# A change to a kernel

A Trainium2 kernel in raw Bass. Each change is traced through the code before it is run; then its result is given, and at the end why.

## The inputs

From the reference program:

~~~python
kernel_name = 'mk_gps_d2_gnn_r32_1842f0'
~~~

The reference program's inputs, by name, type and shape:

~~~text
x: float32 [625, 1024]
src: int32 [10625]
dst: int32 [10625]
edge_weight: float32 [10625]
L0_gnn_W: float32 [1024, 1024]
L0_mix_gamma1: float32 [1024]
L0_mix_beta1: float32 [1024]
L0_mix_wq: float32 [1024, 16, 64]
L0_mix_wk: float32 [1024, 16, 64]
L0_mix_wv: float32 [1024, 16, 64]
L0_mix_wo: float32 [16, 64, 1024]
L0_mix_w1: float32 [1024, 128]
L0_mix_b1: float32 [128]
L0_mix_w2: float32 [128, 1024]
L0_mix_b2: float32 [1024]
L0_ffn_gate_w: float32 [1024, 8]
L0_ffn_gate_up_w: float32 [8, 1024, 128]
L0_ffn_down_w: float32 [8, 64, 1024]
L1_gnn_rms_w: float32 [1024]
L1_gnn_W_down: float32 [1024, 256]
L1_gnn_Wl: float32 [256, 256]
L1_gnn_Wr: float32 [256, 256]
L1_gnn_att: float32 [4, 64]
L1_gnn_W_up: float32 [256, 1024]
L1_mix_Wq: float32 [1024, 1024]
L1_mix_Wk: float32 [1024, 1024]
L1_mix_Wv: float32 [1024, 1024]
L1_mix_Wo: float32 [1024, 1024]
L1_mix_bo: float32 [1024]
L1_mix_proj: float32 [266, 64]
L1_ffn_gate_w: float32 [16, 1024]
L1_ffn_We1: float32 [16, 511, 1024]
L1_ffn_be1: float32 [16, 511]
L1_ffn_We3: float32 [16, 511, 1024]
L1_ffn_be3: float32 [16, 511]
L1_ffn_We2: float32 [16, 1023, 512]
L1_ffn_be2: float32 [16, 1023]
L1_ffn_Ws1: float32 [1023, 1024]
L1_ffn_bs1: float32 [1023]
L1_ffn_Ws3: float32 [1023, 1024]
L1_ffn_bs3: float32 [1023]
L1_ffn_Ws2: float32 [1023, 1024]
L1_ffn_bs2: float32 [1023]
~~~

## The kernel

This version passes the check below. Parts that the changes do not touch are left out, as marked.

~~~python
from contextlib import ExitStack
import concourse.bass as bass
from concourse import mybir
F32 = mybir.dt.float32
BF16 = mybir.dt.bfloat16
F32R = mybir.dt.float32r
F16 = mybir.dt.float16
I32 = mybir.dt.int32
ACT = mybir.ActivationFunctionType
ALU = mybir.AluOpType
AX = mybir.AxisListType
P = 128
N = 625
T = 5
R = N // T
D = 1024
K = D // P
HALF = 512
# ... lines 19 to 22 left out
GH, GD = 4, 64
HID = GH * GD
NE0, FF0 = 8, 64
# ... lines 26 to 32 stand in the diff
TOKEN_PIECES = ((0, 313), (313, 312))
class Steps:
    def __init__(self, sem):
        self.sem, self.n = sem, 0
# ... lines 37 to 40 left out
class Router:
    def __init__(self, sb, scope, name, ne):
        self.p = sb(name + "_p", [R, T, ne], scope=scope)
        self.left = sb(name + "_left", [R, T, ne], scope=scope)
# ... lines 45 to 68 left out
class Weights:
# ... lines 70 to 74 left out
    def issue(self, sp, until=None):
        while self.issued < (len(self.sources) if until is None else until):
            n, src = self.issued, self.sources[self.issued]
            slot = self.slot_of[n]
            if self.loads(slot, n):
                last = max(m for m in range(n) if self.slot_of[m] == slot)
                if last >= len(self.freed):
                    break
                sp.wait_ge(*self.freed[last])
            sp.dma_start(self.ring[:, slot, 0:src.shape[1]], src).then_inc(self.loaded[slot], 16)
            self.issued += 1
    def free(self, sem, value):
        self.freed.append((sem, value))
# ... lines 88 to 94 left out
def gps_kernel(nc, a, out):
    ctx = ExitStack()
    with ctx:
        def sem(name):
            return ctx.enter_context(nc.semaphore(name))
        def sb(name, shape, dt=F32, scope=ctx):
            return scope.enter_context(nc.sbuf_tensor(name, shape, dt))
# ... lines 102 to 116 left out
        ident = sb("ident", [P, P])
        ones = sb("ones", [P, P])
        res = sb("res", [R, T, D])
# ... lines 120 to 126 left out
        banks = [ctx.enter_context(nc.psum_tensor(f"bank{i}", [P, HALF], F32)) for i in range(8)]
        d_filled, d_emptied = sem("d_filled"), sem("d_emptied")
# ... lines 129 to 180 left out
        def dve_add_to_res(v, beside=None):
            for n, (t, cols, bank) in enumerate(rows_tiles(v)):
                v.tensor_tensor(res[:, t, cols], bank, res[:, t, cols], ALU.add).then_inc(d_emptied, 1)
# ... lines 184 to 187 left out
        def dve_layer_norm(v, src, dst, eps, halves_done=False):
# ... lines 189 to 216 left out
        def evac_transposes(eng, ring, parity, dst, put, chunks=K, scaled=False):
            for k in range(parity, chunks, 2):
                bank = ring.consume(eng)
                put(dst[:, k, 0:4 * R], bank[:, 0:4 * R], k).then_inc(ring.emptied, 1)
# ... lines 221 to 273 left out
        def pe_gemm_rows(pe, act_t, halves=2, chunks=K, beside=None, before=None):
# ... lines 275 to 288 left out
        def pe_gemm_cols(pe, act_t, halves=2, chunks=K, ring=dring, beside=None):
# ... lines 290 to 312 left out
        def rows_tiles(v, halves=2):
# ... lines 314 to 316 left out
        def cols_tiles(eng, halves=2, ring=dring):
# ... lines 318 to 369 left out
        added = [sem("added_0"), sem("added_1")]
# ... lines 371 to 386 left out
        with nc.Block() as block:
            @block.tensor
            def _(pe):
# ... lines 390 to 410 left out
                def beside(n):
                    turn_next(n)
                    turn_norm(n)
                pe_gemm_rows(pe, xn_t, before=wait_tile, beside=beside)
# ... lines 415 to 456 left out
            def _(pool):
# ... lines 458 to 466 left out
                pool.iota(spare_row.bitcast(I32), [[1, 1]], base=N * N, channel_multiplier=1).then_inc(spare_set, 1)
                pool.wait_ge(tables_clear, 32)
                for b in range(EB):
# ... lines 470 to 476 left out
                    if b >= 2:
                        pool.wait_ge(added[b % 2], 16 * (b // 2))
                    pool.indirect_dma_start(
                        out=tables_d[b % 2], out_offset=bass.IndirectOffsetOnAxis(ap=edge_at[:, b:b + 1], axis=0),
                        in_=edge_sums[:, b, :], in_offset=None, compute_op=ALU.add).then_inc(added[b % 2], 16)
# ... lines 482 to 486 left out
                pool.wait_ge(added[0], 16 * ((EB + 1) // 2))
                pool.wait_ge(added[1], 16 * (EB // 2))
# ... lines 489 to 501 left out
            def dve_ids(v):
# ... lines 503 to 507 left out
                halves = "p (k c) -> p k c"
# ... lines 509 to 625 left out
            def _(s):
# ... lines 627 to 637 left out
                s.dma_start(ints[0:R, 3 * P:3 * P + EB], a["dst"]).then_inc(ints_in, 16)
# ... lines 639 to 693 left out
        def spare(name, shape, scope=None):
# ... lines 695 to 715 left out
        def pe_logits(pe, act_t, gate, ne, before=None):
# ... lines 717 to 724 left out
        def dve_top2(v, r, ne, call):
# ... lines 726 to 739 left out
            left = r.p
            for n in range(2):
# ... lines 742 to 746 left out
                if n == 0:
                    step(v.scalar_tensor_tensor(out=r.left[:], in0=r.hot[:, 0, :, :], scalar=-4.0, in1=r.p[:],
                                                op0=ALU.mult, op1=ALU.add))
                    left = r.left
# ... lines 751 to 816 left out
        def logits_of(v, first):
# ... lines 818 to 824 left out
            v.tensor_reduce(
                logit[:, first:first + GB, :].rearrange("r b h -> r (b h)"),
                lrelu.rearrange("r b (h d) -> r (b h) d", d=GD), AX.X, ALU.add).then_inc(logits_made, 1)
# ... lines 828 to 894 left out
        def add_up(v, t):
            after(v, dve_step)
            for h in range(2):
                cols = slice(h * HALF, (h + 1) * HALF)
                v.tensor_tensor(res[:, t, cols], dring.consume(v)[0:R, :], res[:, t, cols], ALU.add).then_inc(d_emptied, 1)
# ... lines 900 to 906 left out
        with nc.Block() as block:
            @block.tensor
            def _(pe):
# ... lines 910 to 1047 left out
                pe.transpose(bank[0:HEADS, 0:R], hmax[:], ident[0:R, 0:R]).then_inc(d_filled, 1)
# ... lines 1049 to 1153 left out
            def _(pool):
                pool_rank(pool, router, NE0, rank_made)
                pool.memset(no_edge[:], NO_EDGE).then_inc(fills_set, 1)
                for t in range(T):
                    pool.wait_ge(normed.sem, LN_MLP + t + 1)
                    pool.dma_start(res[:, t, :], a["x"][tok(t), :], accum_op=ALU.add).then_inc(x_added[t], 16)
# ... lines 1160 to 1179 left out
            def _(v):
                dve_layer_norm(v, res, kp, 1e-6, halves_done=True)
                def add_agg(n):
                    h, t = agg_order[n]
                    half = slice(h * HALF, (h + 1) * HALF)
# ... lines 1185 to 1196 left out
                def add_output(n):
                    half = slice(n // T * HALF, (n // T + 1) * HALF)
# ... lines 1199 to 1203 left out
                for kind, n in tile_order:
# ... lines 1205 to 1210 left out
                    half = slice(n // T * HALF, (n // T + 1) * HALF)
                    bank = dring.consume(v)[0:R, :]
                    v.tensor_tensor(kp[:, n % T, half], bank, bcast[:, half], ALU.add).then_inc(d_emptied, 1)
# ... lines 1214 to 1265 left out
                for n, (t, cols, bank) in enumerate(rows_tiles(v)):
                    v.tensor_tensor(res[:, t, cols], bank, res[:, t, cols], ALU.add).then_inc(d_emptied, 1)
# ... lines 1268 to 1328 left out
                v.tensor_reduce(hmax[:], kmax[:].rearrange("r t h -> r h t"), AX.X, ALU.max).then_inc(hmax_made, 1)
# ... lines 1330 to 1333 left out
                v.tensor_scalar(gdiag[:], ident[0:HEADS, 0:HEADS], gmax[:, 0:1], None, ALU.mult).then_inc(gdiag_made, 1)
# ... lines 1335 to 1403 left out
                for n, (t, cols, bank) in enumerate(rows_tiles(v)):
                    v.tensor_tensor(res[:, t, cols], bank, res[:, t, cols], ALU.add).then_inc(d_emptied, 1)
# ... lines 1406 to 1420 left out
            def _(s):
# ... lines 1422 to 1432 left out
                for n in range(2 * T):
                    s.wait_ge(d_emptied, mlp_tiles[n])
                    half = slice(n // T * HALF, (n // T + 1) * HALF)
# ... lines 1436 to 1548 left out
            def _(sp):
# ... lines 1550 to 1560 left out
                sp.dma_start(dst1_i, a["dst"]).then_inc(gat_in, 16)
# ... lines 1562 to 1569 left out
                sp.dma_start(score_d[0:N * (N + 1), :].rearrange("(t p m) h -> p t m h", t=T, m=N + 1)[:, :, 0, :],
# ... lines 1571 to 1577 left out
                def load_scores(t):
                    load_split(scores[:, t % 2, :, :].rearrange("r n h -> r (n h)"),
                               score_d[0:N * N, :].rearrange("(d n) h -> d (n h)", n=N)[tok(t), :], score_in[t % 2])
# ... lines 1581 to 1596 left out
        ffn = scope()
        w_pick = sb("w_pick", [R, 2, T], scope=ffn)
        slot_i = sb("slot_i", [R, 2, T], I32, scope=ffn)
        expert_i = sb("expert_i", [1, 2, AHEAD], I32, scope=ffn)
        node_of = sb("node_of", [P, 2, AHEAD, 2], I32, scope=ffn)
        turns_i = sb("turns_i", [1, 1], I32, scope=ffn)
        nodes_in, xn3_out = sem("nodes_in"), sem("xn3_out")
        picked = sb("picked", [P, D], scope=ffn)
# ... lines 1605 to 1610 stand in the diff
        sq_sum = sb("sq_sum", [P, N], scope=ffn)
        hid_t = turned_a
        bank_g, bank_u, bank_ta, bank_tb, bank_small, bank_o0, bank_o1, bank_u2 = banks
        ta_filled, tb_filled, picked_made, ts_filled, small_picked = (sem(n) for n in (
            "routed_ta_filled", "routed_tb_filled", "routed_picked_made", "small_ts_filled", "small_picked"))
        def turn_big(pe, first=bank_ta, second=bank_tb):
            for bank, k0, filled in ((first, 0, ta_filled), (second, 4, tb_filled)):
                for k in range(4):
                    ins = pe.transpose(bank[:, k * BLK:(k + 1) * BLK], picked[:, (k0 + k) * P:(k0 + k + 1) * P],
                                       ident[:])
                ins.then_inc(filled, 1)
        def turn_small(pe, bank):
            for k in range(K):
                ins = pe.transpose(bank[:, k * SMALL:(k + 1) * SMALL], small_rows[:, k * P:(k + 1) * P],
                                   ident[0:SMALL, 0:SMALL])
            ins.then_inc(ts_filled, 1)
        def keep_first_half(s, bank):
            s.activation(picked_t[:, 0:4, :], bank[:].rearrange("p (k n) -> p k n", n=BLK), ACT.Copy)\
                .then_inc(picked_made, 1)
        def keep_second_half(v, bank):
            v.tensor_copy(picked_t[:, 4:8, :], bank[:].rearrange("p (k n) -> p k n", n=BLK)).then_inc(picked_made, 1)
        def keep_small(v, bank):
            v.tensor_copy(small_t[:], bank[:].rearrange("p (k n) -> p k n", n=SMALL)).then_inc(small_picked, 1)
        def gather(pool, to, index, done):
            pool.indirect_dma_start(out=to[:], out_offset=None, in_=xn3_d,
                                    in_offset=bass.IndirectOffsetOnAxis(ap=index, axis=0)).then_inc(done, 16)
        s12 = scope()
        x3_t = sb("x3_t", [P, K, N], scope=s12)
        gate16 = sb("gate16", [P, (K - 1) * NE1 + GATE_W], scope=s12)
        bs13 = sb("bs13", [P, 2, K], scope=s12)
        hid_sq = sb("hid_sq", [P, N], scope=s12)
        r1 = Router(sb, s12, "r1", NE1)
        earlier = sb("earlier", [P, P], scope=s12)
        before = sb("before", [R, T + 1, NE1], scope=s12)
# ... lines 1645 to 1653 left out
        turn_i = sb("turn_i", [R, AHEAD], I32, scope=s12)
        turn_f = sb("turn_f", [R, 3, AHEAD], scope=s12)
        block_no = sb("block_no", [1, 3, AHEAD], scope=s12)
        blk_done = sb("blk_done", [1, 3, AHEAD, NE1], scope=s12)
# ... lines 1658 to 1670 left out
        with nc.Block() as block:
            @block.tensor
            def _(pe):
# ... lines 1674 to 1701 left out
                pe.wait_ge(picked_in, 16)
                turn_big(pe, bank_o0, bank_o1)
                pe.wait_ge(small_in, 16)
                turn_small(pe, bank_u2)
            @block.vector
            def _(v):
# ... lines 1708 to 1767 left out
                step(v.scalar_tensor_tensor(out=count[:], in0=first_small, scalar=float(SMALL), in1=count[:],
                                            op0=ALU.mult, op1=ALU.add))
                step(v.scalar_tensor_tensor(out=count[:], in0=ends[:, e, 0, :], scalar=-float(BLK), in1=count[:],
                                            op0=ALU.mult, op1=ALU.add))
                step(v.tensor_scalar(count[:], count[:], float(ROWS_BIG), None, ALU.add))
                step(v.tensor_scalar(big, big, float(BLK), None, ALU.mult))
                step(v.tensor_tensor(is_small[:], pos[:], big.unsqueeze(1).to_broadcast([R, T, NE1]), ALU.is_ge))
                step(v.tensor_tensor(is_small[:], is_small[:], count[:].unsqueeze(1).to_broadcast([R, T, NE1]), ALU.mult))
                step(v.scalar_tensor_tensor(out=pos[:], in0=first_big.unsqueeze(1).to_broadcast([R, T, NE1]),
                                            scalar=float(BLK), in1=pos[:], op0=ALU.mult, op1=ALU.add))
                step(v.tensor_tensor(pos[:], pos[:], is_small[:], ALU.add))
                for n, (scale, shift) in enumerate(((1.0, 0.0), (-1.0, NE1 + 1.0))):
                    step(v.tensor_scalar(rest[:], r1.rank[:], scale, shift, ALU.mult, ALU.add))
                    step(v.tensor_tensor(r1.key[:], r1.hit[:], rest[:].unsqueeze(1).to_broadcast([R, T, NE1]), ALU.mult))
                    step(v.tensor_reduce(r1.top[:, n, :], r1.key[:], AX.X, ALU.max))
                    step(v.tensor_tensor(r1.key[:], r1.key[:], per_row(r1.top[:, n, :]), ALU.is_equal))
                    step(v.tensor_tensor(is_small[:], r1.key[:], pos[:], ALU.mult))
                    step(v.tensor_reduce(slot_f[:, n, :], is_small[:], AX.X, ALU.add))
                    step(v.tensor_tensor(r1.key[:], r1.key[:], r1.w[:], ALU.mult))
                    step(v.tensor_reduce(w_pick[:, n, :], r1.key[:], AX.X, ALU.add))
# ... lines 1788 to 1791 left out
                for n, kind in enumerate((0, 1, 1)):
                    step(v.tensor_tensor(blk_done[:, n, :, :],
                                         ends[0:1, e, kind, :].unsqueeze(1).to_broadcast([1, AHEAD, NE1]),
                                         block_no[:, n, :].unsqueeze(2).to_broadcast([1, AHEAD, NE1]), ALU.is_le))
                step(v.tensor_reduce(expert_f[:], blk_done[:], AX.X, ALU.add))
# ... lines 1797 to 1805 left out
                for n, (m, cols, bank) in enumerate(cols_tiles(v)):
# ... lines 1807 to 1811 left out
                    step(v.tensor_tensor(hid_sq[:, cols], hid_t[:, m, cols], hid_t[:, m, cols], ALU.mult))
                    if m == 0:
                        v.tensor_copy(sq_sum[:, cols], hid_sq[:, cols]).then_inc(squares_made, 1)
# ... lines 1815 to 1820 stand in the diff
                keep_small(v, bank_u2)
            @block.scalar
            def _(s):
# ... lines 1824 to 1839 left out
                s.wait_ge(ta_filled, 1)
                keep_first_half(s, bank_o0)
            @block.gpsimd
            def _(pool):
# ... lines 1844 to 1854 left out
                ffn_consts.mark(pool.iota(no_node[:, :, 1], [[1, ROWS_ALL // P]], base=2 * N,
                                          channel_multiplier=ROWS_ALL // P))
                ffn_consts.mark(pool.iota(turn_i[:], [[1, AHEAD]], base=0, channel_multiplier=0))
                after(pool, ffn_consts)
                pool.dma_start(token_d.rearrange("(p j) o -> p (j o)", p=BLK),
# ... lines 1860 to 1869 left out
                pool.dma_start(node_of[:, 0, :, :], token_d[0:ROWS_BIG, :].rearrange("(j p) o -> p j o", p=BLK),
                               allow_slow_non_contiguous=True).then_inc(nodes_in, 16)
                for half in range(2):
                    pool.dma_start(node_of[half * SMALL:(half + 1) * SMALL, 1, :, :],
                                   token_d[ROWS_BIG:, :].rearrange("(j p) o -> p j o", p=SMALL),
                                   allow_slow_non_contiguous=True).then_inc(nodes_in, 16)
                pool.wait_ge(nodes_in, 48)
# ... lines 1877 to 1887 stand in the diff
                sp.dma_start(bs13[:, 0, :], a["L1_bs1"]).then_inc(bias_in, 16)
                sp.dma_start(bs13[:, 1, :], a["L1_bs3"]).then_inc(bias_in, 16)
# ... lines 1890 to 1906 left out
        s13 = scope()
        gate_t = sb("gate_t", [P, 4, BLK], scope=s13)
        unit_t = sb("unit_t", [P, 4, BLK], scope=s13)
        unit_sq = sb("unit_sq", [P, 4, BLK], scope=s13)
        row_sq = sb("row_sq", [P, BLK], scope=s13)
        unit_step = sem("unit_step")
        index_of = sb("index_of", [P, 2], I32, scope=s13)
        place_of = sb("place_of", [P, 2], I32, scope=s13)
        rows_ready = sem("rows_ready")
        unit_sum = sb("unit_sum", [1, BLK], scope=s13)
        b13 = sb("b13", [P, 8], scope=s13)
        b2_b = sb("b2_b", [P, D], scope=s13)
        out_rows = sb("out_rows", [P, D], scope=s13)
        QUARTER = INTER // 2
        small_gu = sb("small_gu", [P, 2, QUARTER], scope=s13)
        small_gate = sb("small_gate", [P, QUARTER], scope=s13)
        small_unit = sb("small_unit", [P, QUARTER], scope=s13)
        small_sq = sb("small_sq", [P, QUARTER], scope=s13)
        small_sums = sb("small_sums", [P, 1], scope=s13)
        small_unit_t = sb("small_unit_t", [P, 2, 2, SMALL], scope=s13)
        small_sum = sb("small_sum", [1, SMALL], scope=s13)
# ... lines 1928 to 1935 stand in the diff
        bs2_b = sb("bs2_b", [R, D], scope=s13)
        slots = wring[0:R].rearrange("p s c -> p (s c)")
        PICKS_AT = 2 * 4096
        SHARED_AT = PICKS_AT + 2 * T * D
        picks = slots[:, PICKS_AT:SHARED_AT].rearrange("r (t n d) -> r n t d", n=2, t=T)
        shared_out = slots[:, SHARED_AT:SHARED_AT + T * D].rearrange("r (t d) -> r t d", d=D)
        mixed, summed = picks[:, 0], picks[:, 1]
# ... lines 1943 to 1945 left out
        scales_made, first_scaled, second_added = sem("scales_made"), sem("first_scaled"), sem("second_added")
        blocks_done, z_made, res_done, out_in = sem("blocks_done"), sem("z_made"), sem("res_done"), sem("out_in")
# ... lines 1948 to 1953 stand in the diff
        bank_ts, bank_th, bank_os, bank_time = bank_u, bank_u2, bank_ta, bank_tb
        CHUNK_ORDER = (1, 2, 3, 0)
# ... lines 1956 to 1962 stand in the diff
             "g_filled", "u_filled", "gates_made", "hidden_made",
             "hidden_squared", "sums_filled", "sums_clipped", "units_timed", "o_filled", "o_made"))
# ... lines 1965 to 1971 left out
        with nc.Block() as block:
            def turn_loop(eng, body):
                turns = eng.value_load(turns_i[0:1, 0:1], min_val=1, max_val=TURNS)
                body(0, True)
                with eng.Fori(1, TURNS) as i:
# ... lines 1977 to 1987 left out
            def _(pe):
# ... lines 1989 to 1998 left out
                def small_product(w, part):
                    for k in range(K):
                        for half in range(2):
                            ins = pe.matmul(bank_small[half * SMALL:(half + 1) * SMALL, part * QUARTER:(part + 1) * QUARTER],
                                            small_t[:, k, :],
                                            w[:, k * HALF + half * QUARTER:k * HALF + (half + 1) * QUARTER],
# ... lines 2005 to 2012 left out
                def routed(i, first):
                    pe.wait_ge(picked_made, 2 * i + 2)
                    for n, ins in big_product(weights(0, i), lambda n: bank_g[:, n * BLK:(n + 1) * BLK]):
# ... lines 2016 to 2025 left out
                    pe.wait_ge(picked_in, 16 * i + 32)
# ... lines 2027 to 2032 left out
                    pe.matmul(bank_time[0:1, 0:BLK], ones[:, 0:1], row_sq[:], start=True, stop=True)\
                        .then_inc(sums_filled, 1)
                    pe.wait_ge(small_in, 16 * i + 32)
# ... lines 2036 to 2047 left out
                    for c in range(2):
                        ins = pe.transpose(bank_th[:, c * P:(c + 1) * P], small_unit[:, c * P:(c + 1) * P], ident[:])
                    ins.then_inc(th_filled, 1)
                    pe.wait_ge(small_squared, i + 1)
                    pe.matmul(bank_time[0:1, 0:SMALL], small_sums[:], halves_of[:], start=True, stop=True)\
# ... lines 2053 to 2056 left out
                    for c in CHUNK_ORDER:
                        if c == 0:
                            pe.wait_ge(small_timed, i + 1)
                        for h in range(2):
# ... lines 2061 to 2067 stand in the diff
                for n in range(2 * T):
                    t, h = n // 2, n % 2
                    if n < 2:
                        halves[h] = weights(h, turns)
# ... lines 2072 to 2077 left out
                    if n >= 8:
                        pe.wait_ge(d_emptied, SHARED_FROM + n - 7)
                    for k in range(K):
# ... lines 2081 to 2093 stand in the diff
                            v.wait_ge(s_filled, TIME_FROM + n + 1)
                            v.tensor_scalar(hid_t[0:1, 0, at:at + cols], bank[0:1, 0:cols], 1.0, 1e-6, ALU.add, ALU.max)\
                                .then_inc(time_clipped, 1)
# ... lines 2097 to 2106 left out
                    v.wait_ge(tb_filled, i + 2)
                    keep_second_half(v, bank_tb)
                    v.wait_ge(unit_step, i + 1)
                    v.tensor_reduce(row_sq[:], unit_sq[:].rearrange("p c n -> p n c"), AX.X, ALU.add)\
                        .then_inc(hidden_squared, 1)
                    v.wait_ge(sums_filled, i + 1)
                    v.tensor_scalar(unit_sum[:], bank_time[0:1, 0:BLK], 1.0, 1e-6, ALU.add, ALU.max)\
# ... lines 2114 to 2116 left out
                    for half in range(2):
                        rows = slice(half * SMALL, (half + 1) * SMALL)
                        ins = v.tensor_tensor(small_gu[rows].rearrange("p g c -> p (g c)"), bank_small[rows, :],
                                              small_bias[rows, half * INTER:(half + 1) * INTER], ALU.add)
# ... lines 2121 to 2126 left out
                    v.wait_ge(ts_filled, i + 2)
                    keep_small(v, bank_ts)
                    v.wait_ge(small_sums_filled, i + 1)
                    v.tensor_scalar(small_sum[:], bank_time[0:1, 0:SMALL], 1.0, 1e-6, ALU.add, ALU.max)\
# ... lines 2131 to 2133 left out
                    for h, bank in enumerate((bank_o0, bank_o1)):
                        v.wait_ge(o_filled, 2 * i + 1 + h)
                        cols = slice(h * HALF, (h + 1) * HALF)
# ... lines 2137 to 2140 left out
                    for half in range(2):
                        rows = slice(half * SMALL, (half + 1) * SMALL)
                        at = 2 * INTER + half * HALF
                        ins = v.tensor_tensor(small_out[rows, :], bank_os[rows, :], small_bias[rows, at:at + HALF], ALU.add)
                    ins.then_inc(os_made, 1)
# ... lines 2146 to 2161 stand in the diff
                def fused(out, in0, scalar, in1, op0, op1):
                    step(v.scalar_tensor_tensor(out=out, in0=in0, scalar=scalar, in1=in1, op0=op0, op1=op1))
                def dot(left, right, to):
                    step(v.tensor_tensor_reduce(products[:, 0:left.shape[1]], left, right, 1.0, 0.0, ALU.mult, ALU.add,
                                                to))
                def take_shared(n):
                    t, cols = n // 2, slice(n % 2 * HALF, (n % 2 + 1) * HALF)
                    v.wait_ge(d_filled, SHARED_FROM + n + 1)
                    v.tensor_tensor(shared_out[:, t, cols], tail_banks[n % 8][0:R, :], bs2_b[:, cols], ALU.add)\
                        .then_inc(d_emptied, 1)
                    v.wait_ge(d_emptied, SHARED_FROM + n + 1)
                def dot_picks(t):
                    v.wait_ge(picks_in[t], 32 + 32)
                    dot(picks[:, 0, t, :], picks[:, 1, t, :], small[:, DOT, t:t + 1])
                def mix_picks(t):
                    v.wait_ge(first_scaled, t + 1)
                    v.scalar_tensor_tensor(out=mixed[:, t, :], in0=picks[:, 1, t, :],
# ... lines 2179 to 2188 stand in the diff
                w = w_pick
# ... lines 2190 to 2203 stand in the diff
                root_of(small[:, TIMES, :], small[:, S, :], small[:, HALVES, :])
                tiny(small[:, WT, :], w[:], small[:, TIMES, :], ALU.mult)
                fused(tmp, w[:, 0, :], 0.5, t1, ALU.mult, ALU.add)
                tiny(tmp, tmp, w[:, 0, :], ALU.mult)
                step(v.tensor_scalar(tmp, tmp, 0.5, None, ALU.subtract))
                inverse_norm(tmp, every)
                tiny(small[:, A, :], w[:, 0, :], inv, ALU.mult)
                fused(y0, small[:, WT.start, :], 1.0, inv, ALU.add, ALU.mult)
                tiny(tmp, y0, t2, ALU.mult)
                tiny(small[:, INNER, :], small[:, A, :], small[:, DOT, :], ALU.mult)
                tiny(tmp, tmp, small[:, INNER, :], ALU.subtract)
                fused(tmp, w[:, 1, :], 0.5, tmp, ALU.mult, ALU.add)
                tiny(tmp, tmp, w[:, 1, :], ALU.mult)
                step(v.tensor_scalar(tmp, tmp, 0.5, None, ALU.subtract))
                inverse_norm(tmp, every)
                tiny(small[:, C.start, :], small[:, A, :], inv, ALU.mult)
                tiny(small[:, C.start + 1, :], w[:, 1, :], inv, ALU.mult)
                v.sem_inc(scales_made, 1)
                tiny(y0, y0, small[:, WT.start + 1, :], ALU.add)
                tiny(y0, y0, inv, ALU.mult)
                def close(of, squared):
                    v.wait_ge(squared_rows.sem, squared)
                    step(v.tensor_scalar(small[:, S3, of], small[:, S3, of], 1.0, 1e-6, ALU.add, ALU.max))
                    root_of(small[:, T3, of], small[:, S3, of], small[:, HALVES.start, of])
                    tiny(small[:, TMP, of], small[:, Y0, of], small[:, T3, of], ALU.mult)
# ... lines 2229 to 2237 stand in the diff
                mix_picks(2)
                dot(mixed[:, 2, :], shared_out[:, 2, :], small[:, INNER, 2:3])
                close(slice(0, 3), PICKS_SQUARED + 2)
                take_shared(6)
# ... lines 2242 to 2252 stand in the diff
                step(v.tensor_scalar(small[:, LAST, 0:1], small[:, LAST, 0:1], 1.0, None, ALU.add))
                take_shared(9)
                dot(mixed[:, 4, right], shared_out[:, 4, right], small[:, LAST, 3:4])
                tiny(small[:, LAST, 1:2], small[:, LAST, 1:2], small[:, LAST, 3:4], ALU.add)
                last = slice(4, 5)
                v.wait_ge(squared_rows.sem, PICKS_SQUARED + 5)
                step(v.tensor_scalar(small[:, S3, last], small[:, LAST, 2:3], small[:, LAST, 0:1], 1e-6, ALU.add, ALU.max))
# ... lines 2260 to 2268 stand in the diff
                    if squared_rows.n:
                        after(s, squared_rows)
                    squared_rows.mark(s.activation(squares[:, 0:row.shape[1]], row, ACT.Square, accum_out=to))
# ... lines 2272 to 2275 left out
                def square_shared(t):
                    s.wait_ge(d_emptied, SHARED_FROM + 2 * t + 2)
                    square(shared_out[:, t, :], small[:, S3, t:t + 1])
                def give_roots(times, of):
                    if times:
                        s.wait_ge(to_root.sem, rooted.n + 1)
                        rooted.mark(s.activation(small[:, T3, of], small[:, S3, of], ACT.Sqrt))
                    s.wait_ge(to_root.sem, rooted.n + 1)
                    rooted.mark(s.activation(small[:, ROOT, of], small[:, E, of], ACT.Sqrt, scale=2.0))
                load_biases(s, 0)
                def routed(i, first):
                    s.wait_ge(biases_in, 16 * i + 16)
                    s.wait_ge(g_filled, i + 1)
                    for n, c in enumerate(CHUNK_ORDER):
                        ins = s.activation(gate_t[:, c, :], bank_g[:, n * BLK:(n + 1) * BLK], ACT.Silu,
                                           bias=b13[:, c:c + 1])
                    ins.then_inc(gates_made, 1)
                    s.wait_ge(ta_filled, i + 2)
                    keep_first_half(s, bank_ta)
# ... lines 2295 to 2323 left out
                for t in range(T):
                    s.activation(mixed[:, t, :], picks[:, 0, t, :], ACT.Copy,
# ... lines 2326 to 2328 left out
                give_roots(True, slice(0, 3))
                square_shared(3)
                give_roots(True, slice(3, 4))
                for h in range(2):
                    s.wait_ge(d_emptied, SHARED_FROM + 2 * T - 1 + h)
                    square(shared_out[:, T - 1, h * HALF:(h + 1) * HALF], small[:, LAST, 2 * h:2 * h + 1])
                give_roots(True, slice(4, 5))
            @block.gpsimd
            def _(pool):
# ... lines 2338 to 2342 left out
                def routed(i, first):
                    pool.wait_ge(ta_filled, i + 2)
                    pool.wait_ge(tb_filled, i + 2)
                    pool.tensor_copy(index_of[:, 0:1], node_of[:, 0, bass.ds(i + 2, 1), 0]).then_inc(index_copied, 1)
                    pool.wait_ge(index_copied, 4 * i + 1)
                    pool.sem_inc(rows_ready, 1)
                    gather(pool, picked, index_of[:, 0:1], picked_in)
                    pool.wait_ge(ts_filled, i + 2)
                    pool.tensor_copy(index_of[0:SMALL, 1:2], node_of[0:SMALL, 1, bass.ds(i + 2, 1), 0]).then_inc(index_copied, 1)
                    pool.wait_ge(index_copied, 4 * i + 2)
                    pool.sem_inc(rows_ready, 1)
                    gather(pool, small_rows, index_of[0:SMALL, 1:2], small_in)
                    if first:
                        pool.wait_ge(places_made, 4)
# ... lines 2357 to 2359 left out
                    pool.tensor_copy(place_of[:, 0:1], node_of[:, 0, bass.ds(i, 1), 1]).then_inc(index_copied, 1)
                    pool.tensor_copy(place_of[:, 1:2], small_place[:, bass.ds(i, 1)]).then_inc(index_copied, 1)
                    pool.wait_ge(index_copied, 4 * i + 4)
# ... lines 2363 to 2367 left out
                    pool.wait_ge(os_made, i + 1)
                    pool.sem_inc(rows_ready, 1)
                    pool.indirect_dma_start(out=routed_halves,
# ... lines 2371 to 2376 stand in the diff
                pool.wait_ge(small_stored, turns * 16)
                pool.wait_ge(biases_in, turns * 16 + 16)
                pool.wait_ge(rows_in_all, turns * 32 + 32)
                pool.wait_ge(picked_in, turns * 16 + 32)
# ... lines 2381 to 2390 stand in the diff
                    if first:
                        return
                    expert = sp.value_load(expert_i[0:1, 0, bass.ds(i, 1)], min_val=0, max_val=NE1 - 1)
# ... lines 2394 to 2417 left out
                by_token = routed_d[0:2 * N, :].rearrange("(t p n) d -> t p n d", n=2, t=T)
# ... lines 2419 to 2421 left out
                for t in range(T):
                    for h, cols in enumerate((slice(0, D),) if t < T - 1 else (slice(0, HALF), slice(HALF, D))):
                        sp.wait_ge(res_done, t + h + 1)
                        for r0, n in ((0, 112), (112, R - 112)):
                            sp.dma_start(out[t * R + r0:t * R + r0 + n, cols], res[r0:r0 + n, t, cols]).then_inc(out_in, 16)
                sp.wait_ge(out_in, 32 * (T + 1))
        s13.close()
# ... lines 2429 to 2436 left out
def arrays_of(x, src, dst, edge_weight, **w):
# ... lines 2438 to 2479 left out
    halves = [[b.transpose(0, 2, 1).reshape(NE1, 2, INTER // 2)[:, h] for b in (b1, b3)] for h in range(2)]
# ... lines 2481 to 2493 left out
~~~

## The check

Each version is built for the chip and then run in the instruction-level simulator with its race detector on. The run must end, and the outputs must be finite and agree with the reference within bounds. A version can fail by a data race, a semaphore race, a deadlock, NaN or inf, wrong values, a read of memory that it has not written, or a refusal by the build. The simulator fills memory that was never written with NaN and refuses most reads of bytes that still belong to an earlier tile.

## Change 1, to the kernel above

~~~diff
--- before.py
+++ after.py
@@ -26,7 +26,7 @@
 NE1, INTER = 16, 512
 SLOTS_W = 6
 BLK, SMALL = 128, 64
-TURNS = 2 * N // (SMALL + 1)
+TURNS = (2 * N + (SMALL - 1) * NE1) // BLK
 AHEAD = TURNS + 3
 ROWS_BIG, ROWS_ALL = AHEAD * BLK, AHEAD * (BLK + SMALL)
 GATE_W = 100
@@ -1605,6 +1605,9 @@
         small_rows = sb("small_rows", [SMALL, D], scope=ffn)
         halves_of = sb("halves_of", [P, SMALL], scope=ffn)
         small_place = sb("small_place", [P, AHEAD], I32, scope=ffn)
+        place_f = sb("place_f", [P, AHEAD], scope=ffn)
+        upper_half = sb("upper_half", [P, 1], scope=ffn)
+        places_made = sem("places_made")
         picked_in, small_in = sem("picked_in"), sem("small_in")
         picked_t = sb("picked_t", [P, K, BLK], scope=ffn)
         small_t = sb("small_t", [P, K, SMALL], scope=ffn)
@@ -1815,6 +1818,12 @@
                     else:
                         v.tensor_tensor(sq_sum[:, cols], sq_sum[:, cols], hid_sq[:, cols], ALU.add).then_inc(squares_made, 1)
                     v.wait_ge(squares_made, n + 1)
+                v.wait_ge(nodes_in, 48)
+                v.tensor_tensor(halves_of[:], ident[:, 0:SMALL], ident[:, SMALL:], ALU.add).then_inc(places_made, 1)
+                v.tensor_copy(place_f[:], node_of[:, 1, :, 1]).then_inc(places_made, 1)
+                v.tensor_reduce(upper_half[:], ident[:, SMALL:], AX.X, ALU.add).then_inc(places_made, 1)
+                v.wait_ge(places_made, 3)
+                v.tensor_scalar(small_place[:], place_f[:], 2.0, upper_half[:, 0:1], ALU.mult, ALU.add).then_inc(places_made, 1)
                 v.wait_ge(tb_filled, 1)
                 keep_second_half(v, bank_o1)
                 v.wait_ge(ts_filled, 1)
@@ -1877,11 +1886,6 @@
                 pool.wait_ge(xn3_out, 16)
                 gather(pool, picked, node_of[:, 0, 0, 0:1], picked_in)
                 gather(pool, small_rows, node_of[0:SMALL, 1, 0, 0:1], small_in)
-                pool.wait_ge(ta_filled, 1)
-                pool.wait_ge(tb_filled, 1)
-                gather(pool, picked, node_of[:, 0, 1, 0:1], picked_in)
-                pool.wait_ge(ts_filled, 1)
-                gather(pool, small_rows, node_of[0:SMALL, 1, 1, 0:1], small_in)
             @block.sync
             def _(sp):
                 sp.dma_start(gate16[:], a["gate16"]).then_inc(ffn_in, 16)
@@ -1928,8 +1932,6 @@
         small_bias = sb("small_bias", [P, 2 * INTER + D], scope=s13)
         bias_row = sb("bias_row", [1, 2 * INTER + 2 * D], scope=s13)
         small_out = sb("small_out", [P, HALF], scope=s13)
-        place_f = sb("place_f", [P, AHEAD], scope=s13)
-        upper_half = sb("upper_half", [P, 1], scope=s13)
         squares = sb("squares", [R, D], scope=s13)
         products = out_rows[0:R, :]
         small = region_a[0:R, K * N:].rearrange("r (n t) -> r n t", t=T)
@@ -1948,6 +1950,7 @@
         S, TIMES, WT, DOT, E, ROOT, INV, A, Y0, C, TMP, HALVES, S3, T3, INNER, LAST = (
             slice(0, 2), slice(2, 4), slice(4, 6), 6, 7, 8, 9, 10, 11, slice(12, 14), 14, slice(15, 17), 17, 18, 19,
             20)
+        last_summed = sem("last_summed")
         tail_banks = (bank_g, bank_u, bank_u2, bank_tb, bank_small, bank_ta, bank_o0, bank_o1)
         SHARED_FROM, TIME_FROM = dring.made, sring.made
         PICKS_SQUARED = 2 * T + 1
@@ -1956,7 +1959,7 @@
         def up_part(n):
             return (bank_u, bank_u2)[n // 2][:, n % 2 * BLK:(n % 2 + 1) * BLK]
         biases_in, rows_in_all, biases_spread = sem("biases_in"), sem("bias_rows_in"), sem("biases_spread")
-        index_copied, places_made = sem("index_copied"), sem("places_made")
+        index_copied = sem("index_copied")
         stored, small_stored = sem("stored"), sem("small_stored")
         (g_filled, u_filled, gates_made, hidden_made, hidden_squared,
          sums_filled, sums_clipped, units_timed, o_filled, o_made) = (sem("routed_" + n) for n in (
@@ -2061,7 +2064,6 @@
                             ins = pe.matmul(bank_os[h * SMALL:(h + 1) * SMALL, :], small_unit_t[:, c % 2, c // 2, :],
                                             w[:, c * D + h * HALF:c * D + (h + 1) * HALF], start=(c == 1), stop=(c == 0))
                     ins.then_inc(os_filled, 1)
-                pe.wait_ge(places_made, 1)
                 turns = turn_loop(pe, routed)
                 pe.wait_ge(time_made, 2)
                 halves = [None, None]
@@ -2081,13 +2083,13 @@
                         ins = pe.matmul(tail_banks[n % 8][0:R, :], hid_t[:, k, tok(t)],
                                         halves[h][:, k * HALF:(k + 1) * HALF], start=(k == 0), stop=(k == K - 1))
                     ins.then_inc(d_filled, 1)
+                pe.wait_ge(second_added, T)
+                pe.matmul(bank_ta[0:R, :], ident[0:R, 0:R], mixed[:, T - 1, HALF:D], start=True, stop=False)
+                pe.wait_ge(d_emptied, SHARED_FROM + 2 * T)
+                pe.matmul(bank_ta[0:R, :], ident[0:R, 0:R], shared_out[:, T - 1, HALF:D], start=False, stop=True)\
+                    .then_inc(last_summed, 1)
             @block.vector
             def _(v):
-                v.tensor_tensor(halves_of[:], ident[:, 0:SMALL], ident[:, SMALL:], ALU.add).then_inc(places_made, 1)
-                v.tensor_copy(place_f[:], node_of[:, 1, :, 1]).then_inc(places_made, 1)
-                v.tensor_reduce(upper_half[:], ident[:, SMALL:], AX.X, ALU.add).then_inc(places_made, 1)
-                v.wait_ge(places_made, 3)
-                v.tensor_scalar(small_place[:], place_f[:], 2.0, upper_half[:, 0:1], ALU.mult, ALU.add).then_inc(places_made, 1)
                 def routed(i, first):
                     if first:
                         for n, ((at, cols), bank) in enumerate(zip(TOKEN_PIECES, (bank_o0, bank_o1))):
@@ -2146,16 +2148,18 @@
                 def step(ins):
                     tail.mark(ins)
                     after(v, tail)
-                def root_of(dst, value, halves, half=0.5):
+                def root_of(dst, value, halves, half=0.5, beside=None):
                     v.sem_inc(to_root.sem, 1)
                     to_root.n += 1
+                    if beside:
+                        beside()
                     v.wait_ge(rooted.sem, to_root.n)
                     step(v.reciprocal(halves, dst))
                     step(v.scalar_tensor_tensor(out=halves, in0=value, scalar=half, in1=halves, op0=ALU.mult, op1=ALU.mult))
                     step(v.scalar_tensor_tensor(out=dst, in0=dst, scalar=0.5, in1=halves, op0=ALU.mult, op1=ALU.add))
-                def inverse_norm(half_inner, of):
+                def inverse_norm(half_inner, of, beside=None):
                     step(v.tensor_scalar(small[:, E, of], half_inner, 1.0, 0.5e-6, ALU.add, ALU.max))
-                    root_of(small[:, ROOT, of], small[:, E, of], small[:, HALVES.start, of], half=1.0)
+                    root_of(small[:, ROOT, of], small[:, E, of], small[:, HALVES.start, of], half=1.0, beside=beside)
                     step(v.reciprocal(small[:, INV, of], small[:, ROOT, of]))
                 def tiny(out, in0, in1, op):
                     step(v.tensor_tensor(out, in0, in1, op))
@@ -2179,10 +2183,10 @@
                                            scalar=small[:, C.start + 1, t:t + 1], in1=mixed[:, t, :],
                                            op0=ALU.mult, op1=ALU.add).then_inc(second_added, 1)
                     v.wait_ge(second_added, t + 1)
-                def finish(t, cols, added):
+                def put_time(t, added):
                     v.wait_ge(z_made, added)
-                    if cols.start == 0:
-                        tiny(summed[:, t, 0:1], small[:, Y0, t:t + 1], small[:, T3, t:t + 1], ALU.add)
+                    tiny(summed[:, t, 0:1], small[:, Y0, t:t + 1], small[:, T3, t:t + 1], ALU.add)
+                def finish(t, cols):
                     v.scalar_tensor_tensor(out=res[:, t, cols], in0=summed[:, t, cols], scalar=small[:, INV, t:t + 1],
                                            in1=res[:, t, cols], op0=ALU.mult, op1=ALU.add).then_inc(res_done, 1)
                 turn_loop(v, routed)
@@ -2190,14 +2194,13 @@
                 t1, t2 = (small[:, TIMES.start + n, :] for n in range(2))
                 tmp, inv, y0, every = small[:, TMP, :], small[:, INV, :], small[:, Y0, :], slice(0, T)
                 v.wait_ge(bias_in, 96)
+                dot_picks(0)
                 take_shared(0)
-                dot_picks(0)
+                dot_picks(1)
                 take_shared(1)
-                dot_picks(1)
                 dot_picks(2)
+                dot_picks(3)
                 take_shared(2)
-                dot_picks(3)
-                take_shared(3)
                 dot_picks(4)
                 v.wait_ge(squared_rows.sem, PICKS_SQUARED)
                 step(v.tensor_scalar(small[:, S, :], small[:, S, :], 1.0, 1e-6, ALU.add, ALU.max))
@@ -2229,9 +2232,10 @@
                     tiny(small[:, TMP, of], small[:, TMP, of], small[:, INNER, of], ALU.subtract)
                     inverse_norm(small[:, TMP, of], of)
                 whole, left, right = slice(0, D), slice(0, HALF), slice(HALF, D)
-                take_shared(4)
+                take_shared(3)
                 mix_picks(0)
                 mix_picks(1)
+                take_shared(4)
                 take_shared(5)
                 for t in range(2):
                     dot(mixed[:, t, :], shared_out[:, t, :], small[:, INNER, t:t + 1])
@@ -2242,11 +2246,13 @@
                 mix_picks(3)
                 mix_picks(4)
                 for t in range(3):
-                    finish(t, whole, t + 1)
+                    put_time(t, t + 1)
+                    finish(t, whole)
                 take_shared(7)
                 dot(mixed[:, 3, :], shared_out[:, 3, :], small[:, INNER, 3:4])
                 close(slice(3, 4), PICKS_SQUARED + 3)
-                finish(3, whole, 4)
+                put_time(3, 4)
+                finish(3, whole)
                 take_shared(8)
                 dot(mixed[:, 4, left], shared_out[:, 4, left], small[:, LAST, 1:2])
                 v.wait_ge(squared_rows.sem, PICKS_SQUARED + 4)
@@ -2260,9 +2266,11 @@
                 root_of(small[:, T3, last], small[:, S3, last], small[:, HALVES.start, last])
                 fused(small[:, TMP, last], small[:, T3, last], small[:, Y0, last], small[:, LAST, 1:2],
                       ALU.mult, ALU.subtract)
-                inverse_norm(small[:, TMP, last], last)
-                finish(4, left, 5)
-                finish(4, right, 6)
+                inverse_norm(small[:, TMP, last], last, beside=lambda: put_time(4, 5))
+                finish(4, left)
+                v.wait_ge(last_summed, 1)
+                v.scalar_tensor_tensor(out=res[:, 4, right], in0=bank_ta[0:R, :], scalar=small[:, INV, last],
+                                       in1=res[:, 4, right], op0=ALU.mult, op1=ALU.add).then_inc(res_done, 1)
             @block.scalar
             def _(s):
                 def square(row, to):
@@ -2371,6 +2379,11 @@
                                             out_offset=bass.IndirectOffsetOnAxis(ap=place_of[:, 1:2], axis=0),
                                             in_=small_out[:], in_offset=None).then_inc(small_stored, 16)
                     spread(i + 1)
+                pool.wait_ge(ta_filled, 1)
+                pool.wait_ge(tb_filled, 1)
+                gather(pool, picked, node_of[:, 0, 1, 0:1], picked_in)
+                pool.wait_ge(ts_filled, 1)
+                gather(pool, small_rows, node_of[0:SMALL, 1, 1, 0:1], small_in)
                 spread(0)
                 turns = turn_loop(pool, routed)
                 pool.wait_ge(stored, turns * 16)
@@ -2381,10 +2394,10 @@
                 pool.wait_ge(small_in, turns * 16 + 32)
                 for t in range(T):
                     pool.wait_ge(second_added, t + 1)
-                    for cols in ((slice(0, D),) if t < T - 1 else (slice(0, HALF), slice(HALF, D))):
-                        pool.wait_ge(d_emptied, SHARED_FROM + 2 * t + cols.stop // HALF)
-                        pool.tensor_tensor(summed[:, t, cols], mixed[:, t, cols], shared_out[:, t, cols], ALU.add)\
-                            .then_inc(z_made, 1)
+                    cols = slice(0, D if t < T - 1 else HALF)
+                    pool.wait_ge(d_emptied, SHARED_FROM + 2 * t + cols.stop // HALF)
+                    pool.tensor_tensor(summed[:, t, cols], mixed[:, t, cols], shared_out[:, t, cols], ALU.add)\
+                        .then_inc(z_made, 1)
             @block.sync
             def _(sp):
                 def routed(i, first):
~~~

### Trace

1. The hunks, in order.
- `TURNS` becomes `(2 * N + (SMALL - 1) * NE1) // BLK`, which resizes AHEAD, ROWS_BIG and ROWS_ALL.
- `place_f` and `upper_half` move to scope `ffn`, and the line that makes `places_made` moves up beside them.
- Four places instructions on Vector move into the s12 block, behind `nodes_in` 48.
- The second pair of gathers leaves the s12 pool program and goes ahead of `spread(0)` in s13.
- `last_summed` is new.
- PE loses `wait_ge(places_made, 1)` and gains two matmuls into `bank_ta`.
- `root_of` and `inverse_norm` get `beside`; `finish` splits into `put_time` and `finish`.
- The `take_shared` and `dot_picks` calls are reordered.
- The last right half reads `bank_ta`.
- The pool no longer sums the right half of t=4.

2. TURNS. Old value: 1250 // 65 = 19. New value: (1250 + 63*16) // 128 = 2258 // 128 = 17. Could a routing need more turns? Full blocks hold 128 rows and a remainder of 1 to 64 goes to a small block, so an expert with c rows needs (c+63)//128 big blocks: c=64 gives 0, 65 gives 1, 192 gives 1, 193 gives 2. The sum is at most 2258/128, so 17. Small blocks number at most one per expert, 16. The bound of 17 holds for both kinds.

3. Sizes. AHEAD = 20, ROWS_BIG = 2560, ROWS_ALL = 3840. The iota has 3840/128 = 30 columns with multiplier 30, which is whole. The highest loop index is i = 16, and `bass.ds(i + 2, 1)` reaches 18, below 20. The slack of 3 over TURNS is unchanged. Nothing overruns.

4. Places on Vector in s12. Who writes `node_of` before `place_f` reads it? Three pool DMAs give 16 each, and `v.wait_ge(nodes_in, 48)` is the full total, so all three have landed. `ident` already serves the s12 transposes. The first three instructions bring `places_made` to 3, `wait_ge(places_made, 3)` follows, and the fourth makes 4. No other increments are printed. `small_place` and `halves_of` live in `ffn`. The operands are SBUF fp32 with a [P,1] pointer scalar and an int32 output, and the VectorE page of the Trainium skill allows such a scalar.

5. Does the new wait deadlock? The next Vector wait after the places instructions is `tb_filled` 1, from `turn_big` behind `picked_in` 16, which the pool's first gather raises only after its own `wait_ge(nodes_in, 48)`. Vector therefore already depended on that total before it could finish the block. No new cycle.

6. The PE wait on `places_made` is gone. PE reads `halves_of` in s13 for the small sums. Vector had passed `places_made` 3 inside s12, so the write had completed before Vector left that block. The boundary joins engines: the earlier version's Vector read of `node_of` in s13 had no wait of its own and rested on the pool's wait in s12. `small_place`, the one result Vector does not wait for, is read by the pool behind `wait_ge(places_made, 4)`.

7. Space. `place_f` takes 80 bytes and `upper_half` 4 alongside s12, while `node_of` shrinks by 32 bytes, `small_place` by 8, and several s12 tables by more on their partitions. The growth is small, so the sum is skipped.

8. The moved gathers. Could they overwrite `picked` while PE reads it? They still follow `ta_filled` 1, `tb_filled` 1 and `ts_filled` 1, which complete the s12 transposes. In s13 PE waits for `picked_in` 16*0+32 = 32 and `small_in` 32. The first 16 was consumed before these gathers issue, so no two are in flight on one semaphore. `ta_filled` 2 needs the moved gather, and the moved gather needs only 1. At the end `turns * 16 + 32` still matches 16 + 16 + 16*turns. Whether a left-out s12 line waits on `picked_in` 32 is not shown; the printed waiters ask for 16.

9. The order of shared tiles. New Vector order: dot 0, take 0, dot 1, take 1, dots 2 and 3, take 2, dot 4, then take 3, mixes 0 and 1, takes 4 and 5, mix 2, and later take 6 to take 9. The takes still rise 0 to 9, so `d_filled` and `d_emptied` values match. PE's tile 8 needs one take and tile 9 two, both without a circular need: picks come from stored rows into columns from 8192 on, while the shared product reads `weights(h, turns)`. Does Scalar starve? `square_shared(0)` needs two emptied and (1) needs four. Takes 0 to 3 precede mix 0, and take 5 still precedes mix 2, so even an interleaved form would proceed. The exact left-out Scalar lines are not shown.

10. `bank_ta` reuse. `tail_banks[5]` is `bank_ta`. Tiles 8 and 9 use `bank_g` and `bank_u`. Could PE's first new matmul overwrite tile 5 or collide with its read? It waits `second_added` 5. Vector reaches `mix_picks(4)` after `take_shared(6)`, and each take ends with its own `d_emptied` wait, so tile 5's read is complete. The earlier `bank_os` use ended in the turn loop. Nobody else touches this bank afterwards until Vector's final read.

11. Matmul data. ident[0:125,0:125] times mixed [125,512] gives [125,512], 2048 bytes, exactly one bank. `start=True, stop=False` then `start=False, stop=True` adds onto the same columns and quadrants. This follows the PSUM page of the Trainium skill, where the first matmul clears the bits and the next accumulates. `mixed[:,4]` is complete at `second_added` 5, and `shared_out[:,4,512:]` at SHARED_FROM + 10. Fp32 identity products reproduce the sum closely. The left-out dtype of `wring` cannot be checked, but its slices already multiply against fp32 `small_t`.

12. The last Vector instruction waits `last_summed` 1. It has one PSUM tensor input, a [125,1] SBUF scalar and `res` from SBUF, which is legal. PE waits for take 9, which Vector performs earlier, so no cycle. The time correction touches column 0 only, so the right half needs just mixed plus shared.

13. `z_made`. The pool gives four whole rows and one left half: 1 to 5. `put_time(t, t + 1)`, `(3, 4)` and `(4, 5)` match. The pool's last wait is SHARED_FROM + 8 + 1 = 9 takes, covering the left half. In `beside`, `put_time(4, 5)` reads Y0 and T3, whose root was refined before `inverse_norm`. Scalar meanwhile writes ROOT only. `finish(4, left)` follows the step's own wait.

14. `res_done` reaches 3 + 1 + 2 = 6. The stores for t=4 wait 5 and 6, in the order left then right, so each store sees its data.

15. Weighing: no printed line yields a fault. The riskiest new access is PE's write into `bank_ta`. It is closed by `pe.wait_ge(second_added, T)`, which lies behind `take_shared(5)`, and the read back is closed by `v.wait_ge(last_summed, 1)`. The forecast is a pass, with residual doubt in the left-out lines.

Verdict before the run: it passes the check (chance of passing: 88 in 100).

### Result

The version passed the check.

## Why change 1 passed

A near version failed with a data race:

~~~text
PsumBankConflict: PSUM bank conflict (core 0): DVE READ(bank1) and the earlier PE WRITE(bank1) both use PSUM bank 1, partitions 0-31, and nothing orders them: the earlier instruction is PE instruction #4623 and engine DVE is only synchronized with PE instructions through #4622.
Prior Instruction I-10413 :  PE Matmult wait:S[second_added]>=5 out=[dt.float32@bank1_set:[[512, 125], [1, 512]]] in=[dt.float32@wring_set+16896:[[24576, 125], [1, 512]], dt.float32@ident_set:[[128, 125], [1, 125]]] start_tensor_calc=True stop_tensor_calc=False tile_size=(128, 128) tile_position=(0, 0) 
[cut]
~~~

From that version to this one (the hunks that bear on the fault; 3 others are left out):

~~~diff
--- before.py
+++ after.py
@@ -2085,7 +2085,7 @@
                     ins.then_inc(d_filled, 1)
                 pe.wait_ge(second_added, T)
-                pe.matmul(bank_u[0:R, :], ident[0:R, 0:R], mixed[:, T - 1, HALF:D], start=True, stop=False)
+                pe.matmul(bank_ta[0:R, :], ident[0:R, 0:R], mixed[:, T - 1, HALF:D], start=True, stop=False)
                 pe.wait_ge(d_emptied, SHARED_FROM + 2 * T)
-                pe.matmul(bank_u[0:R, :], ident[0:R, 0:R], shared_out[:, T - 1, HALF:D], start=False, stop=True)\
+                pe.matmul(bank_ta[0:R, :], ident[0:R, 0:R], shared_out[:, T - 1, HALF:D], start=False, stop=True)\
                     .then_inc(last_summed, 1)
             @block.vector
@@ -2263,8 +2267,8 @@
                 fused(small[:, TMP, last], small[:, T3, last], small[:, Y0, last], small[:, LAST, 1:2],
                       ALU.mult, ALU.subtract)
-                inverse_norm(small[:, TMP, last], last)
-                finish(4, left, 5)
+                inverse_norm(small[:, TMP, last], last, beside=lambda: put_time(4, 5))
+                finish(4, left)
                 v.wait_ge(last_summed, 1)
-                v.scalar_tensor_tensor(out=res[:, 4, right], in0=bank_u[0:R, :], scalar=small[:, INV, last],
+                v.scalar_tensor_tensor(out=res[:, 4, right], in0=bank_ta[0:R, :], scalar=small[:, INV, last],
                                        in1=res[:, 4, right], op0=ALU.mult, op1=ALU.add).then_inc(res_done, 1)
             @block.scalar
~~~

The change adds `ident` matmuls that put `mixed[:, T - 1, HALF:D] + shared_out[:, T - 1, HALF:D]` into a reused bank. The first waits only for `second_added` 5; `pe.wait_ge(d_emptied, SHARED_FROM + 2 * T)` comes after it. The bank must therefore be one whose last Vector read precedes `mix_picks(4)`.

`bank_ta` is `tail_banks[5]`. Its reader, `take_shared(5)`, ends with a `d_emptied` wait and stands before `mix_picks(2)`, so `second_added` 5 covers it. `v.wait_ge(last_summed, 1)` orders the read back.

The near version wrote `bank_u`, which is `banks[1]` and `tail_banks[1]`, the bank of tiles 1 and 9. Tile 9 is read by `take_shared(9)`, issued after `mix_picks(4)`. The message names PE #4623, waiting `S[second_added]>=5`, with input `wring_set+16896`. That offset is 8192 + 8 * 1024 + 512, `mixed`'s right half for t = 4. DVE is synchronized only through #4622, likely the matmul that raises tile 9's `d_filled`; the DVE read is likely `take_shared(9)`.

The checker's message states the conflict. The Trainium skill's PSUM page agrees: different engines must be kept apart by bank and quadrant. The pass itself proves nothing about a chip.

The trace in hindsight. The forecast was right. Step 10 decided it: tile 5 maps to `bank_ta`, tiles 8 and 9 to `bank_g` and `bank_u`, and take 5 is complete before `second_added` 5. Step 12 closed the read back.

Step 2 took the block-splitting rule partly from left-out count lines, step 8 left open an s12 wait on `picked_in` 32, step 9 left out the Scalar and `weights` lines, and step 11 the dtype of `wring`. The pass settles these for the simulated inputs. The bound of 17 turns for every routing rests on the arithmetic 2258 // 128 and was not run for other routings.

To carry over. When an added matmul reuses a PSUM bank from a rotating set, list every tile mapped to that bank and check that the semaphore awaited before the first write, not before the second, already covers the other engine's last read of it.
